# A change to a kernel

A Trainium2 kernel in raw Bass. Each change is traced through the code before it is run; then its result is given, and at the end why.

## The inputs

From the reference program:

~~~python
kernel_name = 'mk_adaln_d2_jaxref_r8_4d25de'
~~~

The reference program's inputs, by name, type and shape:

~~~text
L0_attn_x: float32 [4, 1024, 128]
L0_attn_Wq: float32 [128, 128]
L0_attn_bq: float32 [128]
L0_attn_Wk: float32 [128, 128]
L0_attn_bk: float32 [128]
L0_attn_Wv: float32 [128, 128]
L0_attn_bv: float32 [128]
L0_attn_Wo: float32 [128, 128]
L0_attn_bo: float32 [128]
L0_attn_alpha: float32 [16, 5]
L0_attn_phi: float32 [16, 5]
L0_attn_temperature: float32 [1]
L0_attn_gamma: float32 [128]
L0_attn_beta: float32 [128]
L0_ffn_Wg: float32 [128, 16]
L0_ffn_bg: float32 [16]
L0_ffn_W1: float32 [16, 128, 512]
L0_ffn_b1: float32 [16, 512]
L0_ffn_W2: float32 [16, 512, 128]
L0_ffn_b2: float32 [16, 128]
L0_c: float32 [4, 128]
L0_wmod: float32 [128, 768]
L1_attn_wq: float32 [16, 64, 128]
L1_attn_wk: float32 [16, 64, 128]
L1_attn_wv: float32 [16, 64, 128]
L1_attn_wo: float32 [128, 1024]
L1_ffn_router_weight: float32 [128, 8]
L1_ffn_gate_up_proj: float32 [8, 128, 256]
L1_ffn_gate_up_proj_bias: float32 [8, 256]
L1_ffn_down_proj: float32 [8, 128, 128]
L1_ffn_down_proj_bias: float32 [8, 128]
L1_c: float32 [4, 128]
L1_wmod: float32 [128, 768]
~~~

## The kernel

This version passes the check below. Parts that the changes do not touch are left out, as marked.

~~~python
from contextlib import ExitStack
import numpy as np
import concourse.bass as bass
from concourse import mybir
ALU = mybir.AluOpType
ACT = mybir.ActivationFunctionType
AX = mybir.AxisListType
F32 = mybir.dt.float32
F16 = mybir.dt.float16
BF16 = mybir.dt.bfloat16
U32 = mybir.dt.uint32
P = 128
D = 128
B = 4
L = 1024
T = B * L
NT = T // P
TB = L // P
QB = 512
NC = T // QB
H0, HD0 = 16, 8
NF = 5
FREQS = [31.0, 37.0, 41.0, 43.0, 47.0]
NBH = B * H0
QROWS = 3 * HD0
KROWS = 6 * HD0
SROWS = KROWS + 4
MAGIC = 12582912.0
TURN = 6.283185005187988
EPS = 1e-5
E0, CAP, HF = 16, 256, 512
H1, HD1 = 16, 64
HP = H1 // 2
# ... lines 34 to 39 stand in the diff
        self.sems = []
def sems(nc, g, *names):
    got = [nc.alloc_semaphore(n) for n in names]
    g.sems += got
    return got
def clear_sems(nc, g):
    nc.clear_and_free_semaphores(g.sems)
    nc.all_engine_barrier()
    g.sems = []
def two(nc, g, name):
    return sems(nc, g, name + "_even", name + "_odd")
def stage_mod(nc, g):
    with ExitStack() as ctx:
        c_sb = ctx.enter_context(nc.sbuf_tensor("c_sb", [P, 2, B], F32))
        sc_sb = ctx.enter_context(nc.sbuf_tensor("sc_sb", [P, 2, B], F32))
        wm_sb = ctx.enter_context(nc.sbuf_tensor("wm_sb", [P, 2, 6 * D], F32))
        ps_mod = ctx.enter_context(nc.psum_tensor("ps_mod", [P, 2, 6, B], F32))
        ps_bc = ctx.enter_context(nc.psum_tensor("ps_bc", [P, 6, 4, D], F32))
        gab = ctx.enter_context(nc.sbuf_tensor("gab", [P, 4, 2, 2, B], F32))
        cols = ctx.enter_context(nc.sbuf_tensor("cols", [P, 6, B], F32))
        spread = ctx.enter_context(nc.sbuf_tensor("spread", [P, 6 * B, P], F32))
        small_in, x_in, silu_done, mod_mm, dve, cols_done, spread_done, bc_mm, bc_copied = sems(
            nc, g, "small_in", "x_in", "silu_done", "mod_mm", "mod_dve", "cols_done", "spread_done", "bc_mm", "bc_copied")
        small = [
            (c_sb[:, 0, :], g.src["c0"]), (c_sb[:, 1, :], g.src["c1"]), (wm_sb[:, 0, :], g.src["wm0"]), (wm_sb[:, 1, :], g.src["wm1"]),
            (g.ident[:], g.src["k_ident"]), (g.gamma[:], g.src["gamma_d"]), (g.beta[:], g.src["beta_d"]),
        ]
        block = ctx.enter_context(nc.Block())
        @block.sync
        def _(sp):
            for dst, src in small:
                sp.dma_start(dst, src).then_inc(small_in, 16)
            for k in range(4):
                sp.dma_start(g.x[:, TB * k:TB * (k + 1), :],
                             g.src["x_d"][L * k:L * (k + 1), :].rearrange("(t p) d -> p t d", p=P)).then_inc(x_in, 16)
            sp.wait_ge(x_in, 64)
        @block.scalar
        def _(act):
            act.wait_ge(small_in, 16 * len(small))
            nc.scalar.activation(sc_sb[:], c_sb[:], ACT.Silu).then_inc(silu_done, 1)
        @block.tensor
        def _(pe):
            pe.wait_ge(silu_done, 1)
            for y in range(2):
                for j in range(6):
                    last = nc.tensor.matmul(ps_mod[:, y, j, :], wm_sb[:, y, D * j:D * (j + 1)], sc_sb[:, y, :],
                                            start=True, stop=True)
            last.then_inc(mod_mm, 1)
            pe.wait_ge(spread_done, 6 * B)
            for n in range(6 * B):
                last = nc.tensor.matmul(ps_bc[:, n // 4, n % 4, :], spread[:, n, :], g.ident[:], start=True, stop=True)
            last.then_inc(bc_mm, 1)
        @block.vector
        def _(v):
            v.wait_ge(mod_mm, 1)
            nc.vector.tensor_copy(g.mod[:], ps_mod[:]).then_inc(dve, 1)
            v.wait_ge(dve, 1)
            for y in range(2):
                for j in (1, 4):
                    nc.vector.tensor_scalar(g.mod[:, y, j, :], g.mod[:, y, j, :], 1.0, None, ALU.add).then_inc(dve, 1)
                for k, j in enumerate((2, 5)):
                    nc.vector.tensor_scalar(gab[:, 0, y, k, :], g.mod[:, y, j, :], 0.0, 2.0, ALU.is_ge, ALU.mult).then_inc(dve, 1)
                    nc.vector.scalar_tensor_tensor(out=gab[:, 3, y, k, :], in0=g.mod[:, y, j, :], scalar=-1.0,
                                                   in1=g.mod[:, y, j, :], op0=ALU.mult, op1=ALU.max).then_inc(dve, 1)
            v.wait_ge(dve, 13)
            nc.vector.tensor_scalar(gab[:, 1], gab[:, 3], 0.25, None, ALU.max).then_inc(dve, 1)
            nc.vector.tensor_scalar(gab[:, 2], gab[:, 0], -1.0, None, ALU.add).then_inc(dve, 1)
            v.wait_ge(dve, 15)
            for k, j in enumerate((2, 5)):
                nc.vector.tensor_tensor(g.mod[:, :, j, :], gab[:, 1, :, k, :], gab[:, 2, :, k, :], ALU.mult).then_inc(dve, 1)
            v.wait_ge(dve, 17)
            nc.vector.tensor_scalar(cols[:, 0, :], g.mod[:, 0, 2, :], g.gamma[:, 0:1], None, ALU.mult).then_inc(cols_done, 1)
            nc.vector.tensor_scalar(cols[:, 1, :], g.mod[:, 0, 2, :], g.beta[:, 0:1], None, ALU.mult).then_inc(cols_done, 1)
            for k, (y, j) in enumerate(((0, 4), (0, 3), (0, 5), (1, 5))):
                nc.vector.tensor_copy(cols[:, 2 + k, :], g.mod[:, y, j, :]).then_inc(cols_done, 1)
            v.wait_ge(cols_done, 6)
            nc.vector.memset(g.ones[:], 1.0).then_inc(dve, 1)
            v.wait_ge(dve, 18)
            for n in range(6 * B):
                nc.vector.tensor_scalar(spread[:, n, :], g.ones[:], cols[:, n // B, n % B:n % B + 1], None,
# ... lines 120 to 123 left out
def stage_norm(nc, g, y, j, token_major):
    scale, shift = j + 1, j
    with ExitStack() as ctx:
        st = ctx.enter_context(nc.sbuf_tensor(f"st{y}{j}", [P, NT, 6], F32))
        mv = ctx.enter_context(nc.sbuf_tensor(f"mv{y}{j}", [P, NT, 2], F32))
        sd = ctx.enter_context(nc.sbuf_tensor(f"sd{y}{j}", [P, 3, NT], F32))
# ... lines 130 to 159 left out
        def _(act):
            act.wait_ge(veps, 1)
            nc.scalar.activation(sd[:, 1, :], sd[:, 0, :], ACT.Sqrt).then_inc(root, 1)
            for c in range(NC):
                b = c * QB // L
                act.wait_ge(turned, c + 1)
                if token_major:
                    nc.scalar.activation(g.hT[:, c * QB:(c + 1) * QB], psT[:, c, :], ACT.Copy).then_inc(moved, 1)
                else:
                    nc.scalar.activation(g.hT[:, c * QB:(c + 1) * QB], psT[:, c, :], ACT.Identity,
# ... lines 170 to 182 left out
def stage_qkv0(nc, g):
    with ExitStack() as ctx:
        def sb(n, s, dt=F32):
            return ctx.enter_context(nc.sbuf_tensor(n, s, dt))
# ... lines 187 to 232 left out
        def _(pe):
            pe.wait_ge(w_in, 16 * len(loads))
            for c in range(NC):
                hc = g.hT[:, c * QB:(c + 1) * QB]
# ... lines 237 to 346 left out
UNITS = 8
BODY = 2
def slot_plan():
    steps = [(u, s) for u in range(UNITS * BODY) for s in range(NF)]
    total = NF * UNITS * BODY
    read = [k - SLOTS for k in range(SLOTS)]
    slot, after = {}, {}
# ... lines 354 to 356 left out
    read = [q - total for q in read]
    for u, s in steps:
        k = slot[(u, s)]
        after[(u, s)], read[k] = read[k], NF * u + SIN_ORDER.index(s)
    return slot, after
def stage_scores0(nc, g):
    SC, FC, AC, TC, VC, OC = 6, 2, 36, 3, 12, 2
    SUMS = NF - 1
    slot, after = slot_plan()
    with ExitStack() as ctx:
        def sb(n, s, dt=F32):
            return ctx.enter_context(nc.sbuf_tensor(n, s, dt))
# ... lines 369 to 537 left out
        def _(v):
# ... lines 539 to 553 left out
            def add_wave(uu, a, U, back):
# ... lines 555 to 559 left out
                total = acc[:, uu % 2, :, :]
                nc.vector.scalar_tensor_tensor(out=total, in0=wave[:, a, :, :], scalar=acur[:, w, s:s + 1], in1=total,
# ... lines 562 to 583 left out
def stage_out0(nc, g):
    with ExitStack() as ctx:
        def sb(n, s, dt=F32):
            return ctx.enter_context(nc.sbuf_tensor(n, s, dt))
# ... lines 588 to 682 left out
def stage_route0(nc, g):
    with ExitStack() as ctx:
        def sb(n, s, dt=F32):
            return ctx.enter_context(nc.sbuf_tensor(n, s, dt))
# ... lines 687 to 710 left out
        def _(pe):
            pe.wait_ge(w_in, 16 * len(loads))
            for t in range(NT):
                nc.tensor.matmul(psl[:, t, :], g.hT[:, P * t:P * (t + 1)], wg[:], start=True, stop=False)
# ... lines 715 to 725 left out
        def _(v):
# ... lines 727 to 737 left out
            top, low, eid, pos, keep, gate, posc, gi, si, den = [col[:, k, :] for k in range(10)]
# ... lines 739 to 750 left out
            done(nc.vector.reciprocal(gate, den))
# ... lines 752 to 765 left out
            done(nc.vector.tensor_copy(g.gidx[:], gi))
# ... lines 767 to 769 left out
            done(nc.vector.tensor_tensor(g.gate[:], gate, keep, ALU.mult))
            done(nc.vector.tensor_copy(g.sidx[:], si))
            index_ready[0] = n[0]
        @block.gpsimd
        def _(pool):
            pool.wait_ge(zero_out, 32)
            pool.wait_ge(rstep, index_ready[0])
            for t in range(NT):
                pool.indirect_dma_start(g.ROWS, bass.IndirectOffsetOnAxis(ap=g.sidx[:, t:t + 1], axis=0), g.h[:, t, :],
                                        None).then_inc(rows_out, 16)
            pool.wait_ge(rows_out, 16 * NT)
def stage_experts0(nc, g):
# ... lines 782 to 784 left out
    with ExitStack() as ctx:
        def sb(n, s, dt=F32):
            return ctx.enter_context(nc.sbuf_tensor(n, s, dt))
# ... lines 788 to 794 left out
        b1_in, turned, rows_moved, hid_mm, hid_done, y_mm, y_moved, started = sems(
            nc, g, "b1_in", "turned", "rows_moved", "hid_mm", "hid_done", "y_mm", "y_moved", "started")
# ... lines 797 to 813 left out
        def _(pe):
            def first(i, w):
# ... lines 816 to 821 left out
                pe.wait_ge(hid_done, e + 1)
# ... lines 823 to 826 left out
            def second(i, w):
                pe.wait_ge(hid_done, i * NW + (w + 3))
# ... lines 829 to 864 left out
        def _(v):
            v.memset(hid[:, 0, 0, 0:1], 0.0).then_inc(y_mm, NW)
            v.memset(hid[:, 0, 1, 0:1], 0.0).then_inc(hid_done, 2)
# ... lines 868 to 872 left out
            with v.Fori(0, E0 // NW) as i:
                for w in range(NW):
# ... lines 875 to 879 left out
                    ins.then_inc(hid_done, 1)
def stage_combine0(nc, g):
    with ExitStack() as ctx:
        yg = ctx.enter_context(nc.sbuf_tensor("yg", [P, NT, D], F32))
        gated, scaled, added = sems(nc, g, "gated", "scaled", "added")
        gathered = sems(nc, g, *["gathered%d" % b for b in range(B)])
        block = ctx.enter_context(nc.Block())
        @block.gpsimd
        def _(pool):
            for t in range(NT):
                pool.indirect_dma_start(yg[:, t, :], None, g.Y, bass.IndirectOffsetOnAxis(ap=g.gidx[:, t:t + 1], axis=0)
                                        ).then_inc(gathered[t // TB], 16)
        @block.vector
        def _(v):
            for b in range(B):
                v.wait_ge(gathered[b], 16 * TB)
                for t in range(TB * b, TB * (b + 1)):
                    nc.vector.tensor_scalar(yg[:, t, :], yg[:, t, :], g.gate[:, t:t + 1], None, ALU.mult).then_inc(gated, 1)
                yb, xb = yg[:, TB * b:TB * (b + 1), :], g.x[:, TB * b:TB * (b + 1), :]
                v.wait_ge(gated, TB * (b + 1))
                nc.vector.tensor_tensor(yb, yb, g.bc[:, 4, b:b + 1, :].to_broadcast([P, TB, D]), ALU.mult).then_inc(scaled, 1)
                v.wait_ge(scaled, b + 1)
                nc.vector.tensor_tensor(xb, xb, yb, ALU.add).then_inc(added, 1)
            v.wait_ge(added, B)
def stage_attention1(nc, g):
# ... lines 905 to 921 left out
    with ExitStack() as ctx:
        def sb(n, s, dt=F32):
            return ctx.enter_context(nc.sbuf_tensor(n, s, dt))
# ... lines 925 to 932 left out
        yT = sb("yT", [P, T])
# ... lines 934 to 967 left out
        def _(pe):
            pe.wait_ge(const_in, 32)
            def project(b, k):
                if k < 6:
                    c = L * (b % B) + QB * (k % 2)
                    return nc.tensor.matmul(ps_e[:], wqkv[:, k // 2, :], g.hT[:, c:c + QB], start=True, stop=True)
# ... lines 974 to 1142 left out
def stage_route1(nc, g):
    with ExitStack() as ctx:
        def sb(n, s, dt=F32):
            return ctx.enter_context(nc.sbuf_tensor(n, s, dt))
        wr, db, iot = sb("wr", [P, E1]), sb("db", [E1, D]), sb("iot1", [P, E1])
        lg = sb("lg1", [P, NT, E1])
        top, idx, idf = sb("top", [P, NT, 8]), sb("idx", [P, NT, 8], U32), sb("idf", [P, NT, 8])
        col = sb("col1", [P, 6, NT])
        hot, wt = sb("hot", [P, 2, NT, E1]), sb("wt1", [P, NT, E1])
        wT = sb("wT", [E1, T])
        psl = ctx.enter_context(nc.psum_tensor("psl1", [P, NT, E1], F32))
        psw = ctx.enter_context(nc.psum_tensor("psw", [E1, 2, QB], F32))
# ... lines 1155 to 1158 left out
        loads = [(wr[:], g.src["wr1"]), (db[:], g.src["db1"]), (iot[:], g.src["k_iota"][:, 0:E1])]
# ... lines 1160 to 1165 left out
        def _(pe):
            pe.wait_ge(w_in, 16 * len(loads))
            for t in range(NT):
                last = nc.tensor.matmul(psl[:, t, :], g.hT[:, P * t:P * (t + 1)], wr[:], start=True, stop=True)
# ... lines 1170 to 1191 left out
        @block.vector
        def _(v):
            n = [0]
            def done(ins):
                n[0] += 1
                ins.then_inc(chain, 1)
                v.wait_ge(chain, n[0])
            def wide(c):
                return c.rearrange("p (t o) -> p t o", o=1).to_broadcast([P, NT, E1])
            iob = iot[:].rearrange("p (o e) -> p o e", o=1).to_broadcast([P, NT, E1])
            v.wait_ge(w_in, 16 * len(loads))
            v.wait_ge(logits, 1)
            done(nc.vector.tensor_copy(lg[:], psl[:]))
            for t in range(NT):
                nc.vector.max(top[:, t, :], lg[:, t, :]).then_inc(maxes, 1)
            for t in range(NT):
                v.wait_ge(maxes, t + 1)
                nc.vector.max_index(idx[:, t, :], top[:, t, :], lg[:, t, :]).then_inc(maxes, 1)
            v.wait_ge(maxes, 2 * NT)
            done(nc.vector.tensor_copy(idf[:], idx[:]))
            done(nc.vector.tensor_tensor(col[:, 0, :], top[:, :, 1], top[:, :, 0], ALU.subtract))
            v.wait_ge(exped, 1)
            done(nc.vector.tensor_scalar(col[:, 2, :], col[:, 1, :], 1.0, None, ALU.add))
            done(nc.vector.reciprocal(col[:, 3, :], col[:, 2, :]))
            done(nc.vector.tensor_tensor(col[:, 4, :], col[:, 1, :], col[:, 3, :], ALU.mult))
            for k in range(2):
                done(nc.vector.tensor_tensor(hot[:, k], iob, wide(idf[:, :, k]), ALU.is_equal))
                done(nc.vector.tensor_tensor(hot[:, k], hot[:, k], wide(col[:, 3 + k, :]), ALU.mult))
            nc.vector.tensor_tensor(wt[:], hot[:, 0], hot[:, 1], ALU.add).then_inc(weights, 1)
            v.wait_ge(weights, 1)
            nc.vector.tensor_scalar(g.wexp[:], wt[:].rearrange("p t e -> p e t"), 1.0 / GALPHA, None, ALU.mult).then_inc(weights, 1)
            for c in range(NC):
                v.wait_ge(bias_mm, c + 1)
                nc.vector.tensor_copy(g.y[:, 4 * c:4 * c + 4, :], psy[:, c % 2, :, :]).then_inc(bias_done, 1)
            v.wait_ge(weights, 2)
            v.wait_ge(bias_done, NC)
def stage_experts1(nc, g):
    with ExitStack() as ctx:
        def sb(n, s, dt=F32):
            return ctx.enter_context(nc.sbuf_tensor(n, s, dt))
        gu, dn, gb = sb("gu", [P, 2, 2, I1]), sb("dn", [P, 2, D]), sb("gub", [P, 2, 2])
        bu1 = sb("bu1", [P, 2])
        gt, sil, up, hid = sb("gt", [P, 2, QB]), sb("sil", [P, 2, QB]), sb("up", [P, 2, QB]), sb("hid1", [P, 2, QB])
        ps_g = ctx.enter_context(nc.psum_tensor("ps_g", [P, 2, QB], F32))
        ps_u = ctx.enter_context(nc.psum_tensor("ps_u", [P, 2, QB], F32))
        ps_d = ctx.enter_context(nc.psum_tensor("ps_d", [P, 2, 4, D], F32))
        gate_mm, up_mm, gate_cut, silu, up_cut, hid_done, down_mm, summed, bias1, scaled, added = sems(
            nc, g, "x_gate_mm", "x_up_mm", "x_gate_cut", "x_silu", "x_up_cut", "x_hid", "x_down_mm", "x_summed",
            "x_bias1", "x_scaled", "x_added")
        expert_in = two(nc, g, "x_expert_in")
        block = ctx.enter_context(nc.Block())
        C0 = 2
        BC = 2 * NC
        @block.sync
        def _(sp):
            with sp.Fori(0, E1 // 2) as i:
                for w in range(2):
                    sp.wait_ge(down_mm, i * BC + (NC * w + 1))
                    e = i * 2 + w
                    sp.dma_start(gu[:, w, :, :], g.src["gu1"][e]).then_inc(expert_in[w], 16)
                    sp.dma_start(dn[:, w, :], g.src["dn1"][e]).then_inc(expert_in[w], 16)
                    sp.dma_start(gb[:, w, :], g.src["gub1"][e]).then_inc(expert_in[w], 16)
        @block.tensor
        def _(pe):
            def down(i, k):
                w, s = k // NC % 2, k % 2
                pe.wait_ge(hid_done, i * BC + (k + 1))
                pe.wait_ge(summed, i * BC + (k + 1))
                for j in range(4):
                    last = nc.tensor.matmul(ps_d[:, s, j, :], hid[:, s, P * j:P * (j + 1)], dn[:, w, :], start=True, stop=True)
                last.then_inc(down_mm, 1)
            with pe.Fori(0, E1 // 2) as i:
                for k in range(BC):
                    w, c, s = k // NC, k % NC, k % 2
                    if c == 0:
                        pe.wait_ge(expert_in[w], i * 48 + 48)
                    hc = g.hT[:, QB * c:QB * (c + 1)]
                    if k >= 2:
                        pe.wait_ge(gate_cut, i * BC + (k - 1))
                    nc.tensor.matmul(ps_g[:, s, :], gu[:, w, 0, :], hc, start=True, stop=True).then_inc(gate_mm, 1)
# ... lines 1272 to 1279 stand in the diff
            with act.Fori(0, E1 // 2) as i:
                for k in range(BC):
                    act.wait_ge(gate_cut, i * BC + (k + 1))
                    if k >= 2:
                        act.wait_ge(hid_done, i * BC + (k - 1))
                    nc.scalar.activation(sil[:, k % 2, :], gt[:, k % 2, :], ACT.Silu, scale=GALPHA).then_inc(silu, 1)
        @block.vector
        def _(v):
            v.memset(gt[:, 0, 0:1], 0.0).then_inc(down_mm, NC)
            v.memset(gt[:, 0, 1:2], 0.0).then_inc(summed, C0)
            def cuts(i, k):
                w, s = k // NC, k % 2
                if k % NC == 0:
                    v.wait_ge(expert_in[w], i * 48 + 48)
                    nc.vector.tensor_scalar(bu1[:, w:w + 1], gb[:, w, 1:2], 1.0, None, ALU.add).then_inc(bias1, 1)
                    v.wait_ge(bias1, i * 2 + (w + 1))
                v.wait_ge(gate_mm, i * BC + (k + 1))
                if k >= 2:
# ... lines 1298 to 1303 stand in the diff
                v.wait_ge(silu, i * BC + (k + 1))
                v.wait_ge(up_cut, i * BC + (k + 1))
                v.wait_ge(down_mm, i * BC + (k - 1 + NC))
                nc.vector.scalar_tensor_tensor(out=hid[:, s, :], in0=up[:, s, :], scalar=1.0 + GLIM, in1=sil[:, s, :],
                                               op0=ALU.min, op1=ALU.mult).then_inc(hid_done, 1)
            def total(i, k):
                w, c, s = k // NC, k % NC, k % 2
                v.wait_ge(down_mm, i * BC + (k + 1 + NC))
                v.wait_ge(summed, i * BC + (k + C0 - 1))
                for j in range(4):
                    t = 4 * c + j
                    last = nc.vector.scalar_tensor_tensor(out=g.y[:, t, :], in0=ps_d[:, s, j, :],
                                                          scalar=g.wexp[:, bass.ds(i * 2 + w, 1), t],
                                                          in1=g.y[:, t, :], op0=ALU.mult, op1=ALU.add)
                last.then_inc(summed, 1)
            with v.Fori(0, E1 // 2) as i:
                for k in range(BC):
# ... lines 1321 to 1331 stand in the diff
                nc.vector.tensor_tensor(yb, yb, g.bc[:, 5, b:b + 1, :].to_broadcast([P, TB, D]), ALU.mult).then_inc(scaled, 1)
                v.wait_ge(scaled, b + 1)
                nc.vector.tensor_tensor(xb, xb, yb, ALU.add).then_inc(added, 1)
            v.wait_ge(added, B)
def stage_store(nc, g):
    with ExitStack() as ctx:
        (out_done,) = sems(nc, g, "out_done")
        block = ctx.enter_context(nc.Block())
        @block.sync
        def _(sp):
            for b in range(B):
# ... lines 1343 to 1349 stand in the diff
        def sb(n, s, dt=F32):
            return ctx.enter_context(nc.sbuf_tensor(n, s, dt))
        def dram(n, s, dt=F32):
            return nc.dram_tensor(n, s, dt, kind="Internal").ap()
        g.x = sb("x", [P, NT, D])
        g.ident, g.ones = sb("ident", [P, P]), sb("ones", [P, P])
        g.gamma, g.beta = sb("gamma", [P, 1]), sb("beta", [P, 1])
        g.mod = sb("mod", [P, 2, 6, B])
        g.bc = sb("bc", [P, 6, B, D])
        g.KS = dram("ks", [NBH, 6, HD0, L], BF16)
        g.QS = dram("qs", [NBH, 3, HD0, NF, L], BF16)
        g.PH = dram("phd", [NBH, NF, 4, L], BF16)
# ... lines 1362 to 1367 stand in the diff
            with ExitStack() as c1:
                g.h = c1.enter_context(nc.sbuf_tensor("h0", [P, NT, D], F32))
                g.hT = c1.enter_context(nc.sbuf_tensor("hT0", [P, T], F32))
# ... lines 1371 to 1406 stand in the diff
    r = np.arange(P)
    sel = (r[None, :] // HD0 == np.arange(H0)[:, None]).astype(np.float32)
    bf16 = np.dtype("bfloat16")
    mrow = np.zeros((P, QB), bf16)
    mrow[SROWS - 1] = MAGIC
    col = lambda a: f(a.reshape(-1, 1))
    wqkv = f(np.stack([i["L1_attn_" + n].reshape(HP, P, D).transpose(0, 2, 1) for n in ("wq", "wk", "wv")], axis=2))
    return {
        "x_d": f(i["L0_attn_x"].reshape(T, D)),
        "c0": f(i["L0_c"].T), "c1": f(i["L1_c"].T), "wm0": i["L0_wmod"], "wm1": i["L1_wmod"],
        "gamma_d": col(i["L0_attn_gamma"]), "beta_d": col(i["L0_attn_beta"]),
        "wq0": f(i["L0_attn_Wq"].T), "wk0": f(i["L0_attn_Wk"].T), "wv0": f(i["L0_attn_Wv"].T), "wo0": f(i["L0_attn_Wo"].T),
        "bq0": col(i["L0_attn_bq"]), "bk0": col(i["L0_attn_bk"]),
        "bv0": f(i["L0_attn_bv"].reshape(1, D)), "bo0": f(i["L0_attn_bo"].reshape(1, D)),
        "temp": f(i["L0_attn_temperature"].reshape(1, 1)), "phi": col(i["L0_attn_phi"]),
        "alpha_d": f(np.tile(i["L0_attn_alpha"].reshape(1, -1), (1, B))),
        "wg0": i["L0_ffn_Wg"], "bg0": f(i["L0_ffn_bg"].reshape(1, E0)), "w1": i["L0_ffn_W1"],
        "b1": f(i["L0_ffn_b1"].reshape(E0, HF // P, P).transpose(2, 0, 1)),
        "w2": f(i["L0_ffn_W2"].reshape(E0, HF // P, P, D).transpose(0, 2, 1, 3)), "b2": f(i["L0_ffn_b2"].reshape(E0, 1, D)),
        "wqkv1": np.concatenate([wqkv, wqkv[:1]]), "wo1": f(i["L1_attn_wo"].T.reshape(HP, P, D)),
        "wr1": i["L1_ffn_router_weight"], "db1": i["L1_ffn_down_proj_bias"], "dn1": i["L1_ffn_down_proj"],
        "gu1": f(i["L1_ffn_gate_up_proj"].reshape(E1, D, I1, 2).transpose(0, 1, 3, 2)),
        "gub1": f(i["L1_ffn_gate_up_proj_bias"].reshape(E1, I1, 2)),
        "k_iota": np.tile(np.arange(E0, dtype=np.float32), (P, 1)),
        "k_tok": (E0 * CAP + np.arange(NT)[None, :] * P + r[:, None]).astype(np.float32),
        "k_tri": (r[:, None] < r[None, :]).astype(bf16), "k_one": np.ones((P, P), bf16),
        "k_identb": np.eye(P).astype(bf16),
        "k_mask": np.where(r[None, :] > r[:, None], NEG, 0.0).astype(bf16),
        "k_ident": np.eye(P, dtype=np.float32), "k_sel": sel, "k_mrow": mrow,
    }
def kernel(**inputs):
    import concourse.bacc as bacc
    from concourse.bass_utils import run_bass_kernel_spmd
    nc = bacc.Bacc("TRN2", target_bir_lowering=False, num_devices=1)
    arrays = host_arrays({k: np.asarray(v) for k, v in inputs.items()})
    aps = {k: nc.dram_tensor("in_" + k, a.shape, mybir.dt.from_np(a.dtype), kind="ExternalInput").ap() for k, a in arrays.items()}
    out = nc.dram_tensor("out_x", (T, D), F32, kind="ExternalOutput").ap()
    build(nc, aps, out)
    got = run_bass_kernel_spmd(nc, [{"in_" + k: a for k, a in arrays.items()}], core_ids=[0])
    return got.results[0]["out_x"].reshape(B, L, D)
~~~

## The check

Each version is built for the chip and then run in the instruction-level simulator with its race detector on. The run must end, and the outputs must be finite and agree with the reference within bounds. A version can fail by a data race, a semaphore race, a deadlock, NaN or inf, wrong values, a read of memory that it has not written, or a refusal by the build. The simulator fills memory that was never written with NaN and refuses most reads of bytes that still belong to an earlier tile.

## Change 1, to the kernel above

~~~diff
--- before.py
+++ after.py
@@ -34,6 +34,7 @@
 E1, I1 = 8, 128
 GALPHA, GLIM = 1.702, 7.0
 NEG = -1000000000.0
+START = 0
 class Ctx:
     def __init__(self, arrays):
         self.src = arrays
@@ -1272,8 +1273,9 @@
                     if k >= 2:
                         pe.wait_ge(up_cut, i * BC + (k - 1))
                     nc.tensor.matmul(ps_u[:, s, :], gu[:, w, 1, :], hc, start=True, stop=True).then_inc(up_mm, 1)
-                    if k >= 1:
-                        down(i, k - 1)
+                    if k >= 2:
+                        down(i, k - 2)
+                down(i, BC - 2)
                 down(i, BC - 1)
         @block.scalar
         def _(act):
@@ -1298,6 +1300,8 @@
                     v.wait_ge(silu, i * BC + (k - 1))
                 nc.vector.tensor_scalar(gt[:, s, :], ps_g[:, s, :], gb[:, w, 0:1], GLIM, ALU.add, ALU.min).then_inc(gate_cut, 1)
                 v.wait_ge(up_mm, i * BC + (k + 1))
+                if k >= 2:
+                    v.wait_ge(hid_done, i * BC + (k - 1))
                 nc.vector.tensor_scalar(up[:, s, :], ps_u[:, s, :], bu1[:, w:w + 1], 1.0 - GLIM, ALU.add, ALU.max).then_inc(up_cut, 1)
             def hidden(i, k):
                 s = k % 2
@@ -1321,11 +1325,11 @@
                     cuts(i, k)
                     if k >= 1:
                         hidden(i, k - 1)
-                    if k >= 2:
-                        total(i, k - 2)
+                    if k >= 3:
+                        total(i, k - 3)
                 hidden(i, BC - 1)
-                total(i, BC - 2)
-                total(i, BC - 1)
+                for k in range(BC - 3, BC):
+                    total(i, k)
             v.wait_ge(summed, E1 * NC + C0)
             for b in range(B):
                 yb, xb = g.y[:, TB * b:TB * (b + 1), :], g.x[:, TB * b:TB * (b + 1), :]
@@ -1343,7 +1347,7 @@
                 sp.dma_start(g.out[L * b:L * (b + 1), :].rearrange("(t p) d -> p t d", p=P),
                              g.x[:, TB * b:TB * (b + 1), :]).then_inc(out_done, 16)
             sp.wait_ge(out_done, 16 * B)
-def build(nc, a, out):
+def build(nc, a, out, stop=99):
     g = Ctx(a)
     g.out = out
     with ExitStack() as ctx:
@@ -1362,6 +1366,7 @@
         g.NUM = dram("numd", [NBH + 1, 4, HD0 + 1, QB])
         stage_mod(nc, g)
         with ExitStack() as c0:
+          if START < 2:
             g.v9 = c0.enter_context(nc.sbuf_tensor("v9", [P, NBH, TB, HD0 + 1], F32))
             g.alpha = c0.enter_context(nc.sbuf_tensor("alpha", [P, NBH * NF], F32))
             g.vsum = c0.enter_context(nc.sbuf_tensor("vsum", [P, B], F32))
@@ -1371,36 +1376,40 @@
                 stage_norm(nc, g, 0, 0, False)
                 g.vtok = g.h
                 stage_qkv0(nc, g)
-            stage_scores0(nc, g)
-            stage_out0(nc, g)
+            if stop > 1:
+                stage_scores0(nc, g)
+                stage_out0(nc, g)
         g.ROWS = dram("rowsd", [E0 * CAP + T, D])
         g.Y = dram("yd", [E0 * CAP, D])
-        with ExitStack() as c0:
-            g.gate = c0.enter_context(nc.sbuf_tensor("gate", [P, NT], F32))
-            g.gidx = c0.enter_context(nc.sbuf_tensor("gidx", [P, NT], U32))
-            g.sidx = c0.enter_context(nc.sbuf_tensor("sidx", [P, NT], U32))
-            with ExitStack() as c1:
-                g.h = c1.enter_context(nc.sbuf_tensor("h1", [P, NT, D], F32))
-                g.hT = c1.enter_context(nc.sbuf_tensor("hT1", [P, T], F32))
-                stage_norm(nc, g, 0, 3, True)
-                stage_route0(nc, g)
-            stage_experts0(nc, g)
-            stage_combine0(nc, g)
-            clear_sems(nc, g)
-        with ExitStack() as c0:
-            g.hT = c0.enter_context(nc.sbuf_tensor("hT2", [P, T], F32))
-            with ExitStack() as c1:
-                g.h = c1.enter_context(nc.sbuf_tensor("h2", [P, NT, D], F32))
-                stage_norm(nc, g, 1, 0, False)
-            stage_attention1(nc, g)
-        with ExitStack() as c0:
-            g.hT = c0.enter_context(nc.sbuf_tensor("hT3", [P, T], F32))
-            g.h = c0.enter_context(nc.sbuf_tensor("h3", [P, NT, D], F32))
-            stage_norm(nc, g, 1, 3, False)
-            g.y = g.h
-            g.wexp = c0.enter_context(nc.sbuf_tensor("wexp", [P, E1, NT], F32))
-            stage_route1(nc, g)
-            stage_experts1(nc, g)
+        if stop > 2 and START < 3:
+            with ExitStack() as c0:
+                g.gate = c0.enter_context(nc.sbuf_tensor("gate", [P, NT], F32))
+                g.gidx = c0.enter_context(nc.sbuf_tensor("gidx", [P, NT], U32))
+                g.sidx = c0.enter_context(nc.sbuf_tensor("sidx", [P, NT], U32))
+                with ExitStack() as c1:
+                    g.h = c1.enter_context(nc.sbuf_tensor("h1", [P, NT, D], F32))
+                    g.hT = c1.enter_context(nc.sbuf_tensor("hT1", [P, T], F32))
+                    stage_norm(nc, g, 0, 3, True)
+                    stage_route0(nc, g)
+                stage_experts0(nc, g)
+                stage_combine0(nc, g)
+                clear_sems(nc, g)
+        if stop > 3 and START < 4:
+            with ExitStack() as c0:
+                g.hT = c0.enter_context(nc.sbuf_tensor("hT2", [P, T], F32))
+                with ExitStack() as c1:
+                    g.h = c1.enter_context(nc.sbuf_tensor("h2", [P, NT, D], F32))
+                    stage_norm(nc, g, 1, 0, False)
+                stage_attention1(nc, g)
+        if stop > 4:
+            with ExitStack() as c0:
+                g.hT = c0.enter_context(nc.sbuf_tensor("hT3", [P, T], F32))
+                g.h = c0.enter_context(nc.sbuf_tensor("h3", [P, NT, D], F32))
+                stage_norm(nc, g, 1, 3, False)
+                g.y = g.h
+                g.wexp = c0.enter_context(nc.sbuf_tensor("wexp", [P, E1, NT], F32))
+                stage_route1(nc, g)
+                stage_experts1(nc, g)
         stage_store(nc, g)
 def host_arrays(i):
     f = np.ascontiguousarray
~~~

### Trace

1. The diff, in order.
 - `START = 0` is a new module constant.
 - In the tensor block of `stage_experts1`, `down(i, k - 1)` at `k >= 1` becomes `down(i, k - 2)` at `k >= 2`, and `down(i, BC - 2)` is added to the tail. It touches `ps_d`, `hid`, `dn`, `hid_done`, `summed`, `down_mm`.
 - `cuts` gains a wait on `hid_done` before the write of `up[:, s, :]`.
 - The vector loop runs `total(i, k - 3)` instead of `k - 2`, and the tail totals are 13, 14, 15. It touches `g.y`, `ps_d`, `summed`.
 - `build` gains `stop=99`, and the stages move under `if` guards on `stop` and `START`.

2. Guards. With `START = 0` and `stop = 99`, every condition is true. `kernel` calls `build(nc, aps, out)`, so the default applies. The first `if START < 2:` sits at ten columns with its body at twelve, inside `with ExitStack() as c0:`, so `g.v9` and the stages keep their lifetime. The later blocks only move in by one level. `clear_sems` stays in its block. Nothing is skipped, and no allocation is added, so space does not grow.

3. Semaphore bases. `BC = 16`, `NC = 8`, `C0 = 2`. `down_mm` starts at 8 and `summed` at 2, both from the memsets. After n downs `down_mm` is 8+n; after n totals `summed` is 2+n.

4. Does the PE lag deadlock against the DVE lag? PE trip k issues gate(k), up(k), down(k-2). DVE trip k issues cuts(k), hidden(k-1), total(k-3).
 - Trip 0: PE gate(0), up(0); cuts(0) proceeds.
 - Trip 1: cuts(1), then hidden(0), which waits `down_mm >= 7`; the memset gives 8.
 - Trip 2: PE down(0) needs `hid_done >= 1` (DVE trip 1) and `summed >= 1` (it is 2). DVE cuts(2) needs `hid_done >= 1`, already issued on its own queue in trip 1. hidden(1) needs `down_mm >= 8`, met.
 - Trip 3: hidden(2) needs `down_mm >= 9`, which is down(0), PE trip 2. total(0) needs 9 as well.
 - Trip 10: PE down(8) needs `hid_done >= 9` (hidden(8), DVE trip 9) and `summed >= 9`, seven totals, so total(6), also DVE trip 9. DVE total(7) needs down(7), PE trip 9.
 - Trip 15: PE down(13) needs hidden(13) and total(11), both DVE trip 14. hidden(14) and total(12) need down(12), PE trip 14.
 - Tail: down(14) needs hidden(14) and total(12), from trip 15. hidden(15) needs `down_mm >= 22`, 14 downs, so down(13). total(13) follows; down(15) needs hidden(15) and `summed >= 16`, total(13). Then total(14) and total(15).
 Each wait points to work issued earlier on the other queue, so no cycle forms.

5. Can the new `up` write overtake a reader? cuts(k) writes `up[k % 2]`, last read by hidden(k-2). Formerly gate(k) stood behind down(k-2), which waits for hidden(k-2), so `gate_mm` carried that order. Now gate(k) stands behind down(k-3) only. The added `v.wait_ge(hid_done, i * BC + (k - 1))` asks for hidden(0..k-2): at k = 2 one, at k = 15 fourteen, so hidden(13). This closes the order that the lag removed.

6. For k = 0 and 1 of the next `i` there is no such wait. The previous trip ended in total(15), which waits `down_mm >= i*16 + 24`, hence down(15), hence `hid_done` 16 of that trip. hidden(14) and hidden(15) are complete before the next cuts(0).

7. Did other buffers lean on the removed order?
 - `hid`: hidden(k) waits for k-1 downs, so down(k-2), the last reader of its slot, is done.
 - `gt`: cuts(k) waits `silu >= k-1`, which covers silu(k-2); across `i`, hidden(15) waited for silu 16.
 - `sil`: ScalarE waits `hid_done >= k-1`, covering hidden(k-2). Across `i`, silu(0) waits for the new cuts(0), which follows total(15).
 - `ps_g` and `ps_u`: the matmul at k waits for `gate_cut` or `up_cut` at k-1, covering cuts(k-2). For k < 2 of the next `i`, down(15) at the end of the PE trip waited for `hid_done` 16, which stands behind `up_cut` 16. No slot is written early.

8. `ps_d`: down(k) waits for k-1 totals, covering total(k-2), the reader of the same bank. For down(i+1, 0) the threshold 17 means 15 totals, so total(14). Each of `ps_g`, `ps_u` and `ps_d` has 512 fp32 per slot, one 2 KiB bank each; PE and DVE meet in a bank only through these waits. Its RAW side is `down_mm >= k + 1 + NC`, and only the fourth matmul increments; the Trainium skill's TensorE page says matmuls start and complete in program order, so that one increment covers all four.

9. `g.y`: total(k) shares its token tiles with total(k-8). Its wait `summed >= k + 1` means k-1 earlier totals are complete, well past k-8. The final wait `E1 * NC + C0` = 66 equals 2 + 64 increments: four trips of 13 loop totals plus 3 tail totals, 16 each.

10. Could the expert reload overwrite weights now that downs run later? For i = 1, w = 0 the DMA waits `down_mm >= 17`, nine downs, so down(8): `dn[0]` (downs 0 to 7), `gu[0]` and `gb[0]` readers are past, since hidden(8) waited for `up_cut` 9. For w = 1 the threshold 25 means 17 downs, down(1, 0), behind all of trip 0. Is this load reachable? down(1, 0) comes at PE trip 2, well before the `expert_in[1]` wait at k = 8. The increments to `expert_in[w]` come only after both engines passed the earlier 48 count, so no wait can be met by a mixed set. `bu1[w]` is rewritten after its last `up_cut` was waited for by hidden(15).

11. Semaphore ordering of the two sources of `down_mm`: PE's first increment follows hidden(0), which waits for the memset's increment. `hid_done` has one incrementing engine, so the new wait adds no second source.

12. Weighing: the riskiest access is the write of `up` in `cuts` after the PE lag grew; the added `hid_done` wait closes it, and total(15) closes the loop edge. No fault remains on the printed lines, so the forecast is a pass. The guards are debugging switches, but their defaults run everything.

Verdict before the run: it passes the check (chance of passing: 94 in 100).

### Result

The version passed the check.

## Why change 1 passed

A near version failed with a data race:

~~~text
RaceCondition: Single-core race (core 0)
WRITE(up) without proper synchronization with prior op READ(up) which is DVE instruction #6064, but this WRITE is only synchronized with DVE instructions through #6061.
Prior Instruction I-10022 : DVE TensorScalarPtr wait:S[x_down_mm]>=R[DVE_tmp_10019] out=[dt.float32@hid1_set:[[1024, 128], [1, 512]]] in=[dt.float32@up_set:[[1024, 128], [1, 512]], 8, dt.float32@sil_set:[[1024, 128], [1, 512]]] op0=AluOpType.min reverse0=False op1=AluOpType.mult reverse1=False apply_transpose=False is_tensor_scalar_addr=False is_scalar_tensor_tensor=True is_tensor_tensor_scan=False negate_second_output=False  update:S[x_hid]++1
[cut]
~~~

From that version to this one:

~~~diff
--- before.py
+++ after.py
@@ -1301,4 +1301,6 @@
                 nc.vector.tensor_scalar(gt[:, s, :], ps_g[:, s, :], gb[:, w, 0:1], GLIM, ALU.add, ALU.min).then_inc(gate_cut, 1)
                 v.wait_ge(up_mm, i * BC + (k + 1))
+                if k >= 2:
+                    v.wait_ge(hid_done, i * BC + (k - 1))
                 nc.vector.tensor_scalar(up[:, s, :], ps_u[:, s, :], bu1[:, w:w + 1], 1.0 - GLIM, ALU.add, ALU.max).then_inc(up_cut, 1)
             def hidden(i, k):
~~~

The easiest place to break is the reuse of `up[:, s, :]`: `cuts(k)` overwrites the slot that `hidden(k-2)` reads on the same engine.

In the kernel before the change, the PE ran `down(i, k - 1)` each trip, so `down(k-2)` preceded gate(k). It waits for `hid_done`, so `gate_mm` and `up_mm` carried the order back to `cuts(k)`. With `down(i, k - 2)`, only `down(k-3)` precedes gate(k), and those waits reach `hidden(k-3)` alone.

`v.wait_ge(hid_done, i * BC + (k - 1))` restores the missing order: at k = 2 it asks for 1, `hidden(0)`; at k = 15 for 14, `hidden(13)`. For k below 2 of a later `i`, `total(15)` has waited for `down(15)`.

The near version lacks only these two lines. Its message names READ(up) in a min-then-mult instruction updating `x_hid`, which is the one in `hidden`; the WRITE is `cuts`' `tensor_scalar`, the only writer of `up`. It was synchronized through #6061, short of #6064.

The deciding rule comes from the message: DVE queue order alone does not count as synchronization. The VectorE page measures stale same-engine reads after writes, not this write after read; its chip effect is not run.

The trace in hindsight. Step 5 decided it: it found that the PE lag moved gate(k) from behind down(k-2) to behind down(k-3), and that the added `hid_done` wait covers hidden(k-2). The near run confirms that this wait is needed. The pass also agrees with steps 4, 8 and 9 on deadlock, the `ps_d` slots and the final count 66, in the simulator only. No step rested on a left-out line.

To carry over. When a software pipeline's consumer is delayed by one trip on one engine, look for buffers on other engines whose reuse was ordered only through that consumer's place in the queue, and check that a direct wait now covers the last reader.
